# A change to a kernel

A Trainium2 kernel in raw Bass. Each change is traced through the code before it is run; then its result is given, and at the end why.

## The inputs

The reference program's inputs, by name, type and shape:

~~~text
x: float32 [1, 1024, 128]
ctx_1024: float32 [1, 6404, 128]
mask_BxSxS2_bk1: bool [1, 1024, 6404]
L0_xattn_Wq: float32 [128, 128]
L0_xattn_bq: float32 [128]
L0_xattn_Wk: float32 [128, 128]
L0_xattn_bk: float32 [128]
L0_xattn_Wv: float32 [128, 128]
L0_xattn_bv: float32 [128]
L0_xattn_Wo: float32 [128, 128]
L0_xattn_bo: float32 [128]
L0_ffn_gate_w: float32 [8, 128]
L0_ffn_w1: float32 [512, 8, 128]
L0_ffn_b1: float32 [8, 512]
L0_ffn_w2: float32 [128, 8, 512]
L0_ffn_b2: float32 [8, 128]
~~~

## The kernel

This version passes the check below. Parts that the changes do not touch are left out, as marked.

~~~python
import concourse.bass as bass
from concourse import mybir
from contextlib import ExitStack
F32 = mybir.dt.float32
BF16 = mybir.dt.bfloat16
U8 = mybir.dt.uint8
U16 = mybir.dt.uint16
I32 = mybir.dt.int32
ACT = mybir.ActivationFunctionType
ALU = mybir.AluOpType
AX = mybir.AxisListType
P = 128
S, D, H = 1024, 128, 16
HD = D // H
S2 = 6404
E, F = 8, 512
QT = S // P
FT = F // P
T = -(-S2 // P)
PAD = T * P - S2
KW = T * P
SCALE = float(HD) ** -0.5
BIG = 2.0 ** 100
EPS = 1e-5
FOLD_STEPS = 7
GATE_STEPS = 18
NC = 9
CHUNKS = -(-T // 4)
BF16_ONES = 1.0 + 0x3F80 / 2.0 ** 23
BOUND = 40.0
CTX_CUTS = [(1, 12), (12, 24), (24, 36), (36, T)]
SHIFT_ROW = 96
def build(nc, x, ctx_in, mask, Wq, bq, Wk, bk, Wv, bv, Wo, bo, gate_w, w1, b1, w2, b2, out):
    with ExitStack() as es:
        def sb(name, shape, dt):
            return es.enter_context(nc.sbuf_tensor(name, shape, dt))
        def sem(name):
            return es.enter_context(nc.semaphore(name))
        kparts_dram = nc.dram_tensor("kparts_dram", (3, P, P), BF16, kind="Internal").ap()
        qparts_dram = nc.dram_tensor("qparts_dram", (3, P, S), BF16, kind="Internal").ap()
        mask_u8 = sb("mask_u8", [P, QT, KW], U8)
        ctx_sb = sb("ctx_sb", [P, T, D], F32)
        x_sb = sb("x_sb", [P, QT, D], F32)
        arenaA = sb("arenaA", [P, 4096], F32)
        arenaB = sb("arenaB", [P, 4, 1024], F32)
        qS = sb("qS", [P, H, S], BF16)
        arenaC = sb("arenaC", [P, 1664], F32)
        wT = sb("wT", [P, 4, D], F32)
        wk_turned = sb("wk_turned", [P, D], F32)
# ... lines 50 to 59 left out
        nbig = sb("nbig", [P, P], BF16)
        maskT = sb("maskT", [P, 2, S], BF16)
        stat = sb("stat", [P, 5, QT], F32)
        keys = sb("keys", [P, 2, H, P], BF16)
        vcur = sb("vcur", [P, H, 32], F32)
        cnt4 = sb("cnt4", [P, 2, T], F32)
        tcol = sb("tcol", [64, 5], F32)
        headsel = sb("headsel", [P, H], BF16)
        bkcol = sb("bkcol", [P, 1], F32)
        norms = sb("norms", [H, 4], F32)
        shift_fill = sb("shift_fill", [P, 2 * H], BF16)
        bound = sb("bound", [1, 4], F32)
        tri = sb("tri", [64, 64], F32)
        iota_s = sb("iota_s", [64, 64], F32)
        iota_p = sb("iota_p", [64, 1], F32)
        hot = sb("hot", [64, 64], F32)
        plan = sb("plan", [1, 72], I32)
        iota_e = sb("iota_e", [P, QT * E], F32)
        peak = maskT[:, :, :].rearrange("p a q -> p (a q)").bitcast(F32)
        tmax = peak[:, 0:128].rearrange("p (h t) -> p h t", t=QT)
        rmax = peak[:, 768:896].rearrange("p (h t) -> p h t", t=QT)
        mres = peak[:, 128:384].rearrange("p (a k) -> p a k", a=2)
        mparts = peak[:, 384:576].bitcast(BF16).rearrange("p (c k) -> p c k", c=3)
        mpT = peak[:, 576:768].bitcast(BF16).rearrange("p (c k) -> p c k", c=3)
# ... lines 84 to 93 left out
        probs = [arenaB[:, k, :] for k in range(4)] + [early[:, 1024 * k:1024 * k + 1024] for k in range(4)]
# ... lines 95 to 113 left out
        after = ctx_sb[:, :, :].rearrange("p t d -> p (t d)")
# ... lines 115 to 127 left out
        bank = es.enter_context(nc.psum_tensor("bank", [P, 8, 512], F32))
        maskT_ps = bank[:, 7, :].bitcast(BF16)
        b6 = bank[:, 6, :]
        sizes = bank[:, 4:6, :].rearrange("p a (t h) -> p (a t) h", h=H)
        names = ("x_in w_in row_in gate_in b1_in b2_in w1_in w2_in ctx_in ctxpad pad const ln sqrt xnT_ps xT_sb "
                 "q_ps q_sb qw qr qzero wt_ps wt_sb wtb_ps wtb_sb and_ cs_ps cs_sb pl_ps pl_sb plan_ready m_cb "
                 "m_ct m_ctsb m_kv m_kch m_kw m_kr m_mb m_qk m_red m_max m_fin m_finT m_finsb shift cb ct ctsb kv "
                 "kch kw kr vc mb mt mc vn fold or_ qk ex pv ac u_ps u_dve cq_ps cq_sb at_ps x2s ln2 sqrt2 x2T_ps "
                 "x2T_sb lg gt gtexp gT_ps gT_sb hps hact yps yacc b2ps outs vinit sp_at pool_at dve_at pe_at hs "
                 "qn_ps kn_ps bd bd_ps bd_sqrt bd_row kones sqr cc_ps cc_sb kk_ps wk_sb s2 bias kzero vzero "
                 "kshift").split()
        s = {n: sem(n) for n in names}
        ctx_in_s = [sem(f"ctx_in{k}") for k in range(len(CTX_CUTS))]
        mask_in = [sem(f"mask_in{t}") for t in range(QT)]
        block = es.enter_context(nc.Block())
        @block.sync
        def _(sp):
# ... lines 145 to 156 left out
            sp.wait_ge(s["q_sb"], 4)
            sp.dma_start(qparts_dram.rearrange("c p q -> p c q"), qparts[:, :, :]).then_inc(s["qw"], 16)
            sp.wait_ge(s["qw"], 16)
            sp.wait_ge(s["qzero"], 2)
            for c in range(NC):
                sp.dma_start(qS[c * HD:(c + 1) * HD, :, :],
                             qparts_dram[c // 3, :, :].rearrange("(h d) q -> d h q", d=HD)).then_inc(s["qr"], 16)
            def key_rows(i, chain, written, read, used, per_tile):
                sp.wait_ge(chain, i * 4 + 4)
                sp.dma_start(kparts_dram.rearrange("c p k -> p c k"), kparts[:, :, :]).then_inc(written, 16)
                sp.wait_ge(written, i * 16 + 16)
                sp.sem_inc(s["sp_at"], 1)
                sp.wait_ge(used, i * per_tile + 1)
                sp.sem_inc(s["sp_at"], 1)
                for c in range(3):
                    sp.dma_start(keys[c * 3 * HD:(c + 1) * 3 * HD, bass.ds(i % 2, 1), :, :].rearrange("p a h k -> p (a h k)"),
                                 kparts_dram.rearrange("c (d h) k -> (c d) (h k)", h=H)).then_inc(read, 16)
            sp.wait_ge(s["plan_ready"], 1)
            n = sp.value_load(plan[0:1, 64:65], min_val=1, max_val=T)
            partial = sp.value_load(plan[0:1, 66:67], min_val=0, max_val=T)
            sp.wait_ge(s["kzero"], 1)
            sp.wait_ge(s["bias"], 1)
            sp.dma_start(keys[SHIFT_ROW:SHIFT_ROW + 1, :, :, :].rearrange("p b h k -> p (b h k)").rearrange("a (p k) -> a p k", p=P), shift_fill[:, :]).then_inc(s["kshift"], 16)
            general = sp.value_load(plan[0:1, 65:66], min_val=0, max_val=1)
            with sp.If(general):
                with sp.Fori(0, n + 1) as i:
                    key_rows(i, s["m_kch"], s["m_kw"], s["m_kr"], s["m_qk"], 16)
                sp.wait_ge(s["m_kr"], n * 48 + 48)
                sp.sem_inc(s["sp_at"], 1)
                for c in range(3):
                    sp.wait_ge(s["m_finsb"], 1)
                    sp.dma_start(qS[SHIFT_ROW + c:SHIFT_ROW + 1 + c, :, :].rearrange("a h (t q) -> a (h t) q", q=P),
                                 mpT[:, c, :]).then_inc(s["shift"], 16)
            with sp.Fori(0, n + 1) as i:
                key_rows(i, s["kch"], s["kw"], s["kr"], s["qk"], 16)
            sp.wait_ge(s["mb"], partial + 1)
            sp.sem_inc(s["sp_at"], 1)
            sp.dma_start(w1raw, w1.rearrange("(a p) e d -> p a e d", p=P)).then_inc(s["w1_in"], 16)
# ... lines 195 to 199 left out
        def _(pool):
            pool.dma_start(gate_raw[:, :], gate_w).then_inc(s["gate_in"], 16)
            pool.dma_start(b1_raw[:, :], b1).then_inc(s["b1_in"], 16)
            pool.dma_start(b2_sb[:, :], b2).then_inc(s["b2_in"], 16)
            nc.gpsimd.memset(ident[:, :], 0.0).then_inc(s["const"], 1)
            pool.wait_ge(s["const"], 1)
            nc.gpsimd.affine_select(out=ident[:, :], in_=ident[:, :], compare_op=ALU.not_equal, fill=1.0,
# ... lines 207 to 221 left out
            nc.gpsimd.iota(iota_e[:, :], [[0, QT], [1, E]], base=0, channel_multiplier=0,
                           allow_small_or_imprecise_dtypes=True).then_inc(s["const"], 1)
            nc.gpsimd.memset(mask_u8[:, :, 0:PAD], 1).then_inc(s["pad"], 1)
            nc.gpsimd.memset(ctx_sb[:, 0, :], 0.0).then_inc(s["ctxpad"], 1)
            pool.wait_ge(s["ctxpad"], 1)
            pool.dma_start(ctx_sb[PAD:P, 0, :], ctx_in[0, 0:P - PAD, :]).then_inc(s["ctx_in"], 16)
            nc.gpsimd.memset(qS[64:SHIFT_ROW, :, :].bitcast(F32), 0.0).then_inc(s["qzero"], 1)
            nc.gpsimd.memset(qS[SHIFT_ROW:P, :, :].bitcast(F32), BF16_ONES).then_inc(s["qzero"], 1)
            pool.wait_ge(s["qzero"], 2)
            nc.gpsimd.memset(keys[64:P, :, :, :].bitcast(F32), 0.0).then_inc(s["kzero"], 1)
            pool.wait_ge(s["kzero"], 1)
            nc.gpsimd.memset(vcur[:, :, :], 0.0).then_inc(s["vzero"], 1)
            pool.wait_ge(s["vzero"], 1)
            nc.gpsimd.memset(vcur[:, :, HD:HD + 1], 1.0).then_inc(s["vinit"], 1)
            for k in range(len(CTX_CUTS)):
                pool.wait_ge(ctx_in_s[k], 16)
            pool.wait_ge(s["ctx_in"], 16)
            cflat = ctx_sb[:, :, :].rearrange("p t d -> p (t d)")
            third = T // 3 * D
            nc.gpsimd.tensor_tensor(fold, cflat[:, 0:third], cflat[:, third:2 * third], ALU.add).then_inc(s["fold"], 1)
            pool.wait_ge(s["fold"], 1)
            nc.gpsimd.tensor_tensor(fold, fold, cflat[:, 2 * third:3 * third], ALU.add).then_inc(s["fold"], 1)
            w, k = T // 3, 2
            while w > 1:
# ... lines 246 to 260 left out
            def tile_in(i, cb, ct, mb, mask_used, per_tile, first):
                tile = pool.value_load(plan[0:1, bass.ds(i, 1)], min_val=0, max_val=T - 1)
                pool.wait_ge(ct, i + 1)
                nc.gpsimd.tensor_copy(cbuf[:, :], ctx_sb[:, bass.ds(tile, 1), :].rearrange("p a d -> p (a d)")).then_inc(cb, 1)
                if mb is None:
                    return
                pool.wait_ge(mask_used, i * per_tile + first)
                nc.gpsimd.tensor_copy(mbf[:, :, :], mask_u8[:, :, bass.ds(tile * P, P)]).then_inc(mb, 1)
# ... lines 269 to 280 left out
            def step(ins):
                c[0] += 1
                ins.then_inc(done, 1)
                dve.wait_ge(done, c[0])
# ... lines 285 to 298 left out
        def parts3(dve, dst, src, res, chain, base):
            nc.vector.tensor_copy(dst[0], src).then_inc(chain, 1)
            dve.wait_ge(chain, base + 1)
            nc.vector.tensor_tensor(res[0], src, dst[0], ALU.subtract).then_inc(chain, 1)
            dve.wait_ge(chain, base + 2)
            nc.vector.tensor_copy(dst[1], res[0]).then_inc(chain, 1)
            dve.wait_ge(chain, base + 3)
            nc.vector.tensor_tensor(dst[2], res[0], dst[1], ALU.subtract).then_inc(chain, 1)
        @block.vector
        def _(dve):
# ... lines 309 to 347 left out
            nc.vector.tensor_reduce(cnt4[:, 1, :], ob, axis=AX.X, op=ALU.add).then_inc(s["pl_sb"], 1)
# ... lines 349 to 353 left out
            nc.vector.tensor_scalar(tcol[0:T, 1:2], b6[0:T, 1:2], 0.5, None, ALU.is_lt).then_inc(s["pl_sb"], 1)
            dve.wait_ge(s["pl_sb"], 2)
            nc.vector.tensor_tensor(tcol[0:T, 2:3], tcol[0:T, 0:1], tcol[0:T, 1:2], ALU.subtract).then_inc(s["pl_sb"], 1)
            dve.wait_ge(s["bd_ps"], 1)
            nc.vector.tensor_reduce(norms[:, 0:2], bank[0:H, 2, 0:2 * P].rearrange("p (a k) -> p a k", a=2), axis=AX.X, op=ALU.max).then_inc(s["bd"], 1)
            dve.wait_ge(s["bd"], 3)
            nc.vector.tensor_tensor(norms[:, 2:3], norms[:, 0:1], norms[:, 1:2], ALU.mult).then_inc(s["bd"], 1)
            dve.wait_ge(s["pl_ps"], 2)
            nc.vector.tensor_tensor(tcol[0:T, 3:4], b6[0:T, 4:5], tcol[0:T, 1:2], ALU.mult).then_inc(s["pl_sb"], 1)
            dve.wait_ge(s["pl_sb"], 4)
            nc.vector.scalar_tensor_tensor(tcol[0:T, 4:5], b6[0:T, 3:4], tcol[0:T, 2:3], tcol[0:T, 3:4], ALU.mult, ALU.add).then_inc(s["pl_sb"], 1)
            dve.wait_ge(s["pl_sb"], 5)
            nc.vector.tensor_scalar(hot[0:T, :], iota_s[0:T, :], tcol[0:T, 4:5], tcol[0:T, 0:1], ALU.is_equal, ALU.mult).then_inc(s["pl_sb"], 1)
            dve.wait_ge(s["bd_ps"], 2)
            nc.vector.tensor_reduce(bound[:, 0:1], bank[0:1, 4, 0:H], axis=AX.X, op=ALU.max).then_inc(s["bd"], 1)
            dve.wait_ge(s["pl_ps"], 3)
            nc.vector.tensor_copy(plan[0:1, 0:64], b6[0:1, 64:128])
            nc.vector.tensor_copy(plan[0:1, 66:67], b6[0:1, 129:130])
            nc.vector.tensor_scalar(plan[0:1, 64:65], b6[0:1, 128:129], 1.0, None, ALU.max).then_inc(s["pl_sb"], 1)
            dve.wait_ge(s["bd_sqrt"], 1)
            nc.vector.tensor_scalar(bound[:, 2:3], bound[:, 1:2], BOUND / SCALE, None, ALU.is_le).then_inc(s["bd"], 1)
            dve.wait_ge(s["bd"], 6)
            nc.vector.tensor_scalar(plan[0:1, 65:66], bound[:, 2:3], -1.0, 1.0, ALU.mult, ALU.add).then_inc(s["bd"], 1)
            nc.vector.scalar_tensor_tensor(bound[:, 3:4], bound[:, 1:2], -1.0, bound[:, 2:3], ALU.mult, ALU.mult).then_inc(s["plan_ready"], 1)
            dve.wait_ge(s["plan_ready"], 1)
            dve.wait_ge(s["bd_row"], 1)
            nc.vector.tensor_copy(shift_fill[:, :], bank[:, 4, 64:65].broadcast_to([P, 2 * H])).then_inc(s["bias"], 1)
            n = dve.value_load(plan[0:1, 64:65], min_val=1, max_val=T)
            def turned(i, ct, ctsb):
                dve.wait_ge(ct, i + 2)
                nc.vector.tensor_copy(cT[:, :], b6[:, 0:P]).then_inc(ctsb, 1)
            def key_parts(i, kv, kch):
                dve.wait_ge(kv, i + 1)
                parts3(dve, [kparts[:, k, :] for k in range(3)], b6[:, P:2 * P], [kres[:, 0, :]], kch, i * 4)
            general = dve.value_load(plan[0:1, 65:66], min_val=0, max_val=1)
            with dve.If(general):
                nc.vector.memset(rmax[:, :, :], -4.0 * BIG).then_inc(s["m_max"], 1)
                dve.sem_inc(s["m_red"], 2)
                def key_parts_max(i):
                    turned(i, s["m_ct"], s["m_ctsb"])
                    key_parts(i, s["m_kv"], s["m_kch"])
                key_parts_max(0)
                with dve.Fori(0, n) as i:
                    for u in range(16):
                        t, hh = u // 2, u % 2
                        dve.wait_ge(s["m_qk"], i * 16 + u + 18)
                        if u == 0:
                            dve.wait_ge(s["m_max"], i + 1)
                        nc.vector.tensor_reduce(tmax[:, 8 * hh:8 * hh + 8, t], bank[:, 2 * hh:2 * hh + 2, :].rearrange("p a (h k) -> p (a h) k", k=P),
                                                axis=AX.X, op=ALU.max).then_inc(s["m_red"], 1)
                        if u == 3:
                            dve.wait_ge(s["m_kw"], i * 16 + 16)
                            key_parts_max(i + 1)
                    dve.wait_ge(s["m_red"], i * 16 + 18)
                    nc.vector.tensor_tensor(rmax[:, :, :], rmax[:, :, :], tmax[:, :, :], ALU.max).then_inc(s["m_max"], 1)
                dve.wait_ge(s["m_max"], n + 1)
                m2 = rmax[:, :, :].rearrange("p h t -> p (h t)")
                nc.vector.tensor_scalar(mres[:, 0, :], m2, -BIG / 4, -1.0, ALU.max, ALU.mult).then_inc(s["m_fin"], 1)
                dve.wait_ge(s["m_fin"], 1)
                parts3(dve, [mparts[:, k, :] for k in range(3)], mres[:, 0, :], [mres[:, 1, :]], s["m_fin"], 1)
                dve.wait_ge(s["m_finT"], 1)
                nc.vector.tensor_copy(mpT[:, :, :], bank[:, 0, 0:192].bitcast(BF16).rearrange("p (c q) -> p c q", c=3)).then_inc(s["m_finsb"], 1)
                dve.wait_ge(s["m_kr"], n * 48 + 48)
                dve.wait_ge(s["shift"], 48)
                dve.wait_ge(s["kshift"], 16)
                nc.vector.memset(keys[SHIFT_ROW:SHIFT_ROW + 3, :, :, :], 1.0).then_inc(s["kones"], 1)
                dve.wait_ge(s["m_kw"], n * 16 + 16)
                dve.sem_inc(s["dve_at"], 1)
                dve.wait_ge(s["m_mb"], n + 1)
                dve.sem_inc(s["dve_at"], 1)
            def parts(i):
                key_parts(i, s["kv"], s["kch"])
                nc.vector.tensor_copy(vnext[:, :], b6[:, 2 * P:3 * P]).then_inc(s["vn"], 1)
            def mask_in_bf16(i):
                tile = dve.value_load(plan[0:1, bass.ds(i, 1)], min_val=0, max_val=T - 1)
                dve.wait_ge(s["mt"], i + 1)
                nc.vector.tensor_copy(mbf[:, :, :], mask_u8[:, :, bass.ds(tile * P, P)]).then_inc(s["mb"], 1)
            def mask_copy(i):
                dve.wait_ge(s["mt"], i + 2)
                nc.vector.tensor_copy(maskT[:, bass.ds(i % 2, 1), :], maskT_ps.rearrange("p (a q) -> p a q", a=1)).then_inc(s["mc"], 1)
            def value_copy():
                nc.vector.tensor_copy(vcur[:, :, 0:HD], vnext[:, :].rearrange("p (h d) -> p h d", d=HD)).then_inc(s["vc"], 1)
            def add(i, k):
                dve.wait_ge(s["pv"], i * 8 + k + 5)
                dve.wait_ge(s["ac"], i * 8 + k + 2)
                a = accU[:, k // 2, 512 * (k % 2):512 * (k % 2) + 512]
                nc.vector.tensor_tensor(a, bank[:, 4 + k % 2, :], a, ALU.add).then_inc(s["ac"], 1)
            dve.sem_inc(s["ac"], 1)
            mask_in_bf16(0)
# ... lines 443 to 445 left out
            dve.wait_ge(s["vn"], 1)
            value_copy()
            mask_copy(0)
            def tile_sums(i, masks):
                for k in range(8):
                    if k == 0 and masks:
                        mask_in_bf16(i + 1)
                    if k == 1:
                        turned(i + 1, s["ct"], s["ctsb"])
                    if k == 2:
                        dve.wait_ge(s["kw"], i * 16 + 16)
                        parts(i + 1)
                    if k >= 1:
                        add(i, k - 1)
                    if k == 5 and masks:
                        mask_copy(i + 1)
                add(i, 7)
                dve.wait_ge(s["vn"], i + 2)
                value_copy()
# ... lines 465 to 479 left out
            for hf in range(2):
                dve.wait_ge(s["u_ps"], hf + 1)
                U = bank[:, 4 * hf:4 * hf + 4, :].rearrange("p t (k c) -> p (t k) c", c=32)
# ... lines 483 to 512 left out
            def step(ins):
                c[0] += 1
                ins.then_inc(s["gt"], 1)
                dve.wait_ge(s["gt"], c[0])
# ... lines 517 to 552 left out
        def _(act):
# ... lines 554 to 568 left out
            for c in range(CHUNKS + 1):
                if c < CHUNKS:
                    w = min(512, KW - 512 * c)
                    act.wait_ge(s["cc_ps"], c + 1)
                    nc.scalar.activation(ctx_cT[:, c % 2, 0:w], bank[:, c % 2, 0:w], ACT.Copy).then_inc(s["cc_sb"], 1)
                if c >= 1:
                    w = min(512, KW - 512 * (c - 1))
                    act.wait_ge(s["kk_ps"], c)
                    if c < 3:
                        act.wait_ge(s["qn_ps"], 1)
                    else:
                        act.wait_ge(s["kn_ps"], c - 2)
                    nc.scalar.activation(squares[:, (c - 1) % 2, 0:w], bank[:, 6 + (c - 1) % 2, 0:w], ACT.Square, bias=bkcol[:, :]).then_inc(s["sqr"], 1)
            act.wait_ge(s["bd"], 5)
            nc.scalar.activation(bound[:, 1:2], bound[:, 0:1], ACT.Sqrt, scale=1.02).then_inc(s["bd_sqrt"], 1)
            act.wait_ge(s["plan_ready"], 1)
            n = act.value_load(plan[0:1, 64:65], min_val=1, max_val=T)
            act.sem_inc(s["ex"], 2)
            with act.Fori(0, n) as i:
                for u in range(16):
                    act.wait_ge(s["qk"], i * 16 + u + 18)
                    act.wait_ge(s["pv"], i * 8 + u // 2 + 1)
                    nc.scalar.activation(probs[u % 8], bank[:, 2 * (u % 2):2 * (u % 2) + 2, :].rearrange("p a b -> p (a b)"),
                                         ACT.Exp, scale=SCALE).then_inc(s["ex"], 1)
            for k in range(16):
                act.wait_ge(s["wtb_ps"], k + 1)
                dst = w1T[:, k % 8, :, :] if k < 8 else w2T[:, k - 8, :, :]
                nc.scalar.activation(dst, bank[:, (2 if k < 8 else 6) + k % 2, :].rearrange("p (a b) -> p a b", a=FT), ACT.Copy).then_inc(s["wtb_sb"], 1)
                if k == 12:
                    act.wait_ge(s["ln2"], 6)
                    nc.scalar.activation(stat[:, 2, :], stat[:, 1, :], ACT.Sqrt).then_inc(s["sqrt2"], 1)
            act.wait_ge(s["gt"], 2)
# ... lines 601 to 610 left out
        def _(pe):
# ... lines 612 to 673 left out
            nc.tensor.transpose(bank[0:H, 2, P:2 * P], nmax[:, 1, :], ident[:, :]).then_inc(s["bd_ps"], 1)
            pe.wait_ge(s["pl_sb"], 3)
            mm(b6[0:T, 3:4], tri[0:T, 0:T], tcol[0:T, 2:3], start=True, stop=True)
            mm(b6[0:T, 4:5], tri[0:T, 0:T], tcol[0:T, 1:2], start=True, stop=False)
            mm(b6[0:T, 4:5], ones[0:T, 0:T], tcol[0:T, 2:3], start=False, stop=True).then_inc(s["pl_ps"], 1)
            pe.wait_ge(s["bd"], 4)
            mm(bank[0:1, 4, 0:H], norms[:, 2:3], ident[0:H, 0:H], start=True, stop=True).then_inc(s["bd_ps"], 1)
            pe.wait_ge(s["pl_sb"], 6)
            mm(b6[0:1, 64:128], iota_p[0:T, :], hot[0:T, :], start=True, stop=True)
            mm(b6[0:1, 128:129], tcol[0:T, 0:1], ones[0:T, 0:1], start=True, stop=True)
            mm(b6[0:1, 129:130], tcol[0:T, 2:3], ones[0:T, 0:1], start=True, stop=True).then_inc(s["pl_ps"], 1)
            pe.wait_ge(s["plan_ready"], 1)
            mm(bank[:, 4, 64:65], ones[0:1, 0:P], bound[0:1, 3:4], start=True, stop=True).then_inc(s["bd_row"], 1)
            pe.wait_ge(s["pl_sb"], 7)
            n = pe.value_load(plan[0:1, 64:65], min_val=1, max_val=T)
            def turn(i, cb, ct):
                pe.wait_ge(cb, i + 1)
                nc.tensor.transpose(b6[:, 0:P], cbuf[:, :], ident[:, :]).then_inc(ct, 1)
            def project(i, ctsb, kv, values):
                pe.wait_ge(ctsb, i + 1)
                mm(b6[:, P:2 * P], wk_turned[:, :], cT[:, :], start=True, stop=False)
                last = mm(b6[:, P:2 * P], bk_turned[:, :], ones[0:1, 0:P], start=False, stop=True)
                if values:
                    mm(b6[:, 2 * P:3 * P], cT[:, :], wT[:, 2, :], start=True, stop=False)
                    last = mm(b6[:, 2 * P:3 * P], ones[0:1, 0:P], brow[0:1, 2, :], start=False, stop=True)
                last.then_inc(kv, 1)
            pe.wait_ge(s["wk_sb"], 2)
            pe.wait_ge(s["qr"], 16 * NC)
            pe.wait_ge(s["kshift"], 16)
            general = pe.value_load(plan[0:1, 65:66], min_val=0, max_val=1)
            with pe.If(general):
                pe.sem_inc(s["m_ct"], 1)
                pe.sem_inc(s["m_qk"], 16)
                pe.sem_inc(s["m_qk"], 1)
                turn(0, s["m_cb"], s["m_ct"])
                project(0, s["m_ctsb"], s["m_kv"], False)
                with pe.Fori(0, n) as i:
                    pe.wait_ge(s["m_kr"], i * 48 + 48)
                    pe.wait_ge(s["m_mb"], i + 1)
                    for u in range(16):
                        t, hh = u // 2, u % 2
                        pe.wait_ge(s["m_red"], i * 16 + u + 1)
                        for a in range(2):
                            o = bank[:, 2 * hh + a, :]
                            mm(o, nbig[:, :], mbf[:, t, :].rearrange("p (a k) -> p a k", a=1).broadcast_to([P, 4, P]), start=True, stop=False)
                            for b in range(4):
                                h = 8 * hh + 4 * a + b
                                last = mm(o[:, b * P:(b + 1) * P], qS[:, h, t * P:(t + 1) * P], keys[:, bass.ds(i % 2, 1), h, :].rearrange("p a k -> p (a k)"), start=False, stop=(b == 3))
                        last.then_inc(s["m_qk"], 1)
                        if u == 3:
                            pe.wait_ge(s["m_kch"], i * 4 + 4)
                            turn(i + 1, s["m_cb"], s["m_ct"])
                            project(i + 1, s["m_ctsb"], s["m_kv"], False)
# ... lines 727 to 729 left out
                    last = nc.tensor.transpose(pt[:, c * P:(c + 1) * P], mparts[:, c, :], identb[:, :])
                last.then_inc(s["m_finT"], 1)
                pe.wait_ge(s["m_kch"], n * 4 + 4)
                pe.wait_ge(s["shift"], 48)
                pe.wait_ge(s["kones"], 1)
                pe.sem_inc(s["pe_at"], 1)
            pe.sem_inc(s["ct"], 1)
            pe.sem_inc(s["pv"], 4)
            pe.sem_inc(s["qk"], 16)
            pe.sem_inc(s["qk"], 1)
            pe.sem_inc(s["mt"], 1)
            def scores(i, u, ui, tile, hides):
                pe.wait_ge(s["ex"], i * 16 + ui + 1)
                kk = u // 2
                for a in range(2):
                    h = 4 * (kk // 2) + 2 * (u % 2) + a
                    o, cols = bank[:, 2 * (u % 2) + a, :], slice(512 * (kk % 2), 512 * (kk % 2) + 512)
                    if hides:
                        mm(o, nbig[:, :], maskT[:, bass.ds(tile % 2, 1), cols].rearrange("p a q -> p (a q)"), start=True, stop=False)
                    last = mm(o, keys[:, bass.ds(tile % 2, 1), h, :].rearrange("p a k -> p (a k)"), qS[:, h, cols], start=not hides, stop=True)
                last.then_inc(s["qk"], 1)
            def values(i, k, half):
                if half == 0:
                    pe.wait_ge(s["ex"], i * 16 + 2 * k + 4)
                    pe.wait_ge(s["ac"], i * 8 + k + 1)
                if half == 0 and k == 0:
                    pe.wait_ge(s["vc"], i + 1)
                for j in range(4):
                    q = 512 * (j % 2) + 256 * half
                    last = mm(bank[32 * j:32 * j + 32, 4 + k % 2, 256 * half:256 * half + 256], vcur[:, 4 * (k // 2) + j, :],
                              probs[(2 * k + j // 2) % 8][:, q:q + 256], start=True, stop=True, tile_position=(0, 32 * j))
                if half == 1:
                    last.then_inc(s["pv"], 1)
            def mask_turn(i):
                pe.wait_ge(s["mb"], i + 1)
                for t in range(QT):
                    last = nc.tensor.transpose(maskT_ps[:, t * P:(t + 1) * P], mbf[:, t, :], identb[:, :])
                last.then_inc(s["mt"], 1)
            turn(0, s["cb"], s["ct"])
            project(0, s["ctsb"], s["kv"], True)
            mask_turn(0)
            pe.wait_ge(s["kr"], 48)
            pe.wait_ge(s["mc"], 1)
            scores(0, 0, 0, 0, True)
            scores(0, 1, 1, 0, True)
            def tile_steps(i, hides):
                for k in range(8):
                    if k == 7:
                        pe.wait_ge(s["kr"], i * 48 + 96)
                        if hides:
                            pe.wait_ge(s["mc"], i + 2)
                    scores(i, (2 * k + 2) % 16, 2 * k + 2, i + (k == 7), hides)
                    if k >= 1:
                        values(i, k - 1, 1)
                    scores(i, (2 * k + 3) % 16, 2 * k + 3, i + (k == 7), hides)
                    values(i, k, 0)
                    if k == 7:
                        values(i, k, 1)
                    if k == 0:
                        pe.wait_ge(s["vn"], i + 1)
                        turn(i + 1, s["cb"], s["ct"])
                    if k == 1:
                        project(i + 1, s["ctsb"], s["kv"], True)
                    if k == 3 and hides:
                        mask_turn(i + 1)
# ... lines 795 to 801 left out
            def sums_turn(half):
                for t in range(4 * half, 4 * half + 4):
                    for gg in range(4):
                        last = nc.tensor.transpose(bank[:, t, gg * P:(gg + 1) * P], accU[:, gg, t * P:(t + 1) * P], ident[:, :])
                last.then_inc(s["u_ps"], 1)
# ... lines 807 to 819 left out
            def expert_weights(k0, k1):
                pe.wait_ge(s["w1_in" if k0 < E else "w2_in"], 16)
                for k in range(k0, k1):
                    if k >= 2:
                        pe.wait_ge(s["wtb_sb"], k - 1)
                    for a in range(FT):
                        src = w1raw[:, a, k, :] if k < E else w2raw[:, k - E, a * P:(a + 1) * P]
                        last = nc.tensor.transpose(bank[:, (2 if k < E else 6) + k % 2, a * P:(a + 1) * P], src, ident[:, :])
                    last.then_inc(s["wtb_ps"], 1)
# ... lines 829 to 852 left out
            def up(e):
                for k in range(2 * FT):
                    c = e * 2 * FT + k
                    if c >= 2:
                        pe.wait_ge(s["hact"], c - 1)
                    mm(bank[:, 4 + c % 2, :], w1T[:, e, k // 2, :], x2T[:, 512 * (k % 2):512 * (k % 2) + 512],
                       start=True, stop=True).then_inc(s["hps"], 1)
            def down(e):
                pe.wait_ge(s["hact"], (e + 1) * 2 * FT)
                for t in range(QT):
                    c = e * QT + t
                    if c >= 2:
                        pe.wait_ge(s["yacc"], c)
                    for a in range(FT):
                        last = mm(bank[:, 6 + t % 2, 0:P], hT[:, e % 2, a, t * P:(t + 1) * P], w2T[:, e, a, :],
                                  start=(a == 0), stop=(a == FT - 1))
                    last.then_inc(s["yps"], 1)
# ... lines 870 to 884 left out
_INS = ['x', 'ctx_1024', 'mask_BxSxS2_bk1', 'L0_xattn_Wq', 'L0_xattn_bq', 'L0_xattn_Wk', 'L0_xattn_bk', 'L0_xattn_Wv',
        'L0_xattn_bv', 'L0_xattn_Wo', 'L0_xattn_bo', 'L0_ffn_gate_w', 'L0_ffn_w1', 'L0_ffn_b1', 'L0_ffn_w2', 'L0_ffn_b2']
def kernel(**inputs):
# ... lines 888 to 893 left out
    for name in _INS:
        a = _np.ascontiguousarray(inputs[name])
        arrays[f"in_{name}_dram"] = a
        args.append(nc.dram_tensor(f"in_{name}_dram", a.shape, _mybir.dt.from_np(a.dtype), kind="ExternalInput").ap())
    args.append(nc.dram_tensor("out_0_dram", (1, S, D), F32, kind="ExternalOutput").ap())
# ... lines 899 to 902 left out
~~~

## The check

Each version is built for the chip and then run in the instruction-level simulator with its race detector on. The run must end, and the outputs must be finite and agree with the reference within bounds. A version can fail by a data race, a semaphore race, a deadlock, NaN or inf, wrong values, a read of memory that it has not written, or a refusal by the build. The simulator fills memory that was never written with NaN and refuses most reads of bytes that still belong to an earlier tile. The race detector takes semaphore waits and drains, with what follows from them, as order. Queue order serves between TensorE's matmuls and transposes, except in the row-tile case below; on another engine it does not order a compute instruction's write after an earlier compute instruction's read, whatever the distance. It also counts as data races, when nothing orders them, two engines on one PSUM bank and 32-partition quadrant, reads included; two matmuls from different row tiles of one tiling mode into one bank and quadrant; and two Pool instructions in which different Q7 cores both read or both write the same 16 partitions, the cores being counted from each operand's start partition. A wait on an engine's compute instruction covers its earlier compute instructions. Most reads of SBUF or PSUM bytes last written under another tensor's name are refused, padding included.

## Change 1, to the kernel above

~~~diff
--- before.py
+++ after.py
@@ -24,12 +24,15 @@
 EPS = 1e-5
 FOLD_STEPS = 7
 GATE_STEPS = 18
-NC = 9
+COMBOS = [(0, 0), (1, 0), (2, 0), (0, 1), (1, 1), (0, 2), (1, 2)]
+NC = 2 * len(COMBOS)
+KEY_RUNS = [(8, 3), (32, 2), (48, 2)]
+KEY_DMAS = 2 * len(KEY_RUNS)
+G = H // 2
 CHUNKS = -(-T // 4)
 BF16_ONES = 1.0 + 0x3F80 / 2.0 ** 23
 BOUND = 40.0
 CTX_CUTS = [(1, 12), (12, 24), (24, 36), (36, T)]
-SHIFT_ROW = 96
 def build(nc, x, ctx_in, mask, Wq, bq, Wk, bk, Wv, bv, Wo, bo, gate_w, w1, b1, w2, b2, out):
     with ExitStack() as es:
         def sb(name, shape, dt):
@@ -43,7 +46,7 @@
         x_sb = sb("x_sb", [P, QT, D], F32)
         arenaA = sb("arenaA", [P, 4096], F32)
         arenaB = sb("arenaB", [P, 4, 1024], F32)
-        qS = sb("qS", [P, H, S], BF16)
+        qS = sb("qS", [P, G, S], BF16)
         arenaC = sb("arenaC", [P, 1664], F32)
         wT = sb("wT", [P, 4, D], F32)
         wk_turned = sb("wk_turned", [P, D], F32)
@@ -60,15 +63,15 @@
         nbig = sb("nbig", [P, P], BF16)
         maskT = sb("maskT", [P, 2, S], BF16)
         stat = sb("stat", [P, 5, QT], F32)
-        keys = sb("keys", [P, 2, H, P], BF16)
+        keys = sb("keys", [P, G, P], BF16)
+        keys_in = sb("keys_in", [P, G, P], BF16)
         vcur = sb("vcur", [P, H, 32], F32)
         cnt4 = sb("cnt4", [P, 2, T], F32)
         tcol = sb("tcol", [64, 5], F32)
         headsel = sb("headsel", [P, H], BF16)
         bkcol = sb("bkcol", [P, 1], F32)
         norms = sb("norms", [H, 4], F32)
-        shift_fill = sb("shift_fill", [P, 2 * H], BF16)
-        bound = sb("bound", [1, 4], F32)
+        bound = sb("bound", [1, 5], F32)
         tri = sb("tri", [64, 64], F32)
         iota_s = sb("iota_s", [64, 64], F32)
         iota_p = sb("iota_p", [64, 1], F32)
@@ -76,8 +79,8 @@
         plan = sb("plan", [1, 72], I32)
         iota_e = sb("iota_e", [P, QT * E], F32)
         peak = maskT[:, :, :].rearrange("p a q -> p (a q)").bitcast(F32)
-        tmax = peak[:, 0:128].rearrange("p (h t) -> p h t", t=QT)
-        rmax = peak[:, 768:896].rearrange("p (h t) -> p h t", t=QT)
+        tmax = peak[:, 0:128].rearrange("p (w g t) -> p w g t", g=G, t=QT)
+        rmax = peak[:, 768:896].rearrange("p (w g t) -> p w g t", g=G, t=QT)
         mres = peak[:, 128:384].rearrange("p (a k) -> p a k", a=2)
         mparts = peak[:, 384:576].bitcast(BF16).rearrange("p (c k) -> p c k", c=3)
         mpT = peak[:, 576:768].bitcast(BF16).rearrange("p (c k) -> p c k", c=3)
@@ -135,7 +138,7 @@
                  "kch kw kr vc mb mt mc vn fold or_ qk ex pv ac u_ps u_dve cq_ps cq_sb at_ps x2s ln2 sqrt2 x2T_ps "
                  "x2T_sb lg gt gtexp gT_ps gT_sb hps hact yps yacc b2ps outs vinit sp_at pool_at dve_at pe_at hs "
                  "qn_ps kn_ps bd bd_ps bd_sqrt bd_row kones sqr cc_ps cc_sb kk_ps wk_sb s2 bias kzero vzero "
-                 "kshift").split()
+                 "kc m_kc").split()
         s = {n: sem(n) for n in names}
         ctx_in_s = [sem(f"ctx_in{k}") for k in range(len(CTX_CUTS))]
         mask_in = [sem(f"mask_in{t}") for t in range(QT)]
@@ -158,37 +161,38 @@
             sp.dma_start(qparts_dram.rearrange("c p q -> p c q"), qparts[:, :, :]).then_inc(s["qw"], 16)
             sp.wait_ge(s["qw"], 16)
             sp.wait_ge(s["qzero"], 2)
-            for c in range(NC):
-                sp.dma_start(qS[c * HD:(c + 1) * HD, :, :],
-                             qparts_dram[c // 3, :, :].rearrange("(h d) q -> d h q", d=HD)).then_inc(s["qr"], 16)
-            def key_rows(i, chain, written, read, used, per_tile):
+            for w in range(2):
+                for c, (_, part) in enumerate(COMBOS):
+                    row = 64 * w + 8 + HD * c
+                    sp.dma_start(qS[row:row + HD, :, :],
+                                 qparts_dram[part, :, :].rearrange("(g w d) q -> w d g q", w=2, d=HD)[w]).then_inc(s["qr"], 16)
+            def key_rows(i, chain, written, read, copied):
                 sp.wait_ge(chain, i * 4 + 4)
                 sp.dma_start(kparts_dram.rearrange("c p k -> p c k"), kparts[:, :, :]).then_inc(written, 16)
                 sp.wait_ge(written, i * 16 + 16)
                 sp.sem_inc(s["sp_at"], 1)
-                sp.wait_ge(used, i * per_tile + 1)
+                sp.wait_ge(copied, i + 1)
                 sp.sem_inc(s["sp_at"], 1)
-                for c in range(3):
-                    sp.dma_start(keys[c * 3 * HD:(c + 1) * 3 * HD, bass.ds(i % 2, 1), :, :].rearrange("p a h k -> p (a h k)"),
-                                 kparts_dram.rearrange("c (d h) k -> (c d) (h k)", h=H)).then_inc(read, 16)
+                for w in range(2):
+                    for row, parts in KEY_RUNS:
+                        sp.dma_start(keys_in[64 * w + row:64 * w + row + HD * parts, :, :],
+                                     kparts_dram.rearrange("c (d g w) k -> w (c d) g k", d=HD, w=2)[w, 0:HD * parts]).then_inc(read, 16)
             sp.wait_ge(s["plan_ready"], 1)
             n = sp.value_load(plan[0:1, 64:65], min_val=1, max_val=T)
             partial = sp.value_load(plan[0:1, 66:67], min_val=0, max_val=T)
-            sp.wait_ge(s["kzero"], 1)
-            sp.wait_ge(s["bias"], 1)
-            sp.dma_start(keys[SHIFT_ROW:SHIFT_ROW + 1, :, :, :].rearrange("p b h k -> p (b h k)").rearrange("a (p k) -> a p k", p=P), shift_fill[:, :]).then_inc(s["kshift"], 16)
             general = sp.value_load(plan[0:1, 65:66], min_val=0, max_val=1)
             with sp.If(general):
                 with sp.Fori(0, n + 1) as i:
-                    key_rows(i, s["m_kch"], s["m_kw"], s["m_kr"], s["m_qk"], 16)
-                sp.wait_ge(s["m_kr"], n * 48 + 48)
+                    key_rows(i, s["m_kch"], s["m_kw"], s["m_kr"], s["m_kc"])
+                sp.wait_ge(s["m_kr"], n * 16 * KEY_DMAS + 16 * KEY_DMAS)
                 sp.sem_inc(s["sp_at"], 1)
-                for c in range(3):
-                    sp.wait_ge(s["m_finsb"], 1)
-                    sp.dma_start(qS[SHIFT_ROW + c:SHIFT_ROW + 1 + c, :, :].rearrange("a h (t q) -> a (h t) q", q=P),
-                                 mpT[:, c, :]).then_inc(s["shift"], 16)
+                sp.wait_ge(s["m_finsb"], 1)
+                for w in range(2):
+                    for c in range(3):
+                        sp.dma_start(qS[64 * w + c:64 * w + c + 1, :, :].rearrange("a g (t q) -> a (g t) q", q=P),
+                                     mpT[64 * w:64 * w + 64, c, :]).then_inc(s["shift"], 16)
             with sp.Fori(0, n + 1) as i:
-                key_rows(i, s["kch"], s["kw"], s["kr"], s["qk"], 16)
+                key_rows(i, s["kch"], s["kw"], s["kr"], s["kc"])
             sp.wait_ge(s["mb"], partial + 1)
             sp.sem_inc(s["sp_at"], 1)
             sp.dma_start(w1raw, w1.rearrange("(a p) e d -> p a e d", p=P)).then_inc(s["w1_in"], 16)
@@ -225,11 +229,11 @@
             nc.gpsimd.memset(ctx_sb[:, 0, :], 0.0).then_inc(s["ctxpad"], 1)
             pool.wait_ge(s["ctxpad"], 1)
             pool.dma_start(ctx_sb[PAD:P, 0, :], ctx_in[0, 0:P - PAD, :]).then_inc(s["ctx_in"], 16)
-            nc.gpsimd.memset(qS[64:SHIFT_ROW, :, :].bitcast(F32), 0.0).then_inc(s["qzero"], 1)
-            nc.gpsimd.memset(qS[SHIFT_ROW:P, :, :].bitcast(F32), BF16_ONES).then_inc(s["qzero"], 1)
-            pool.wait_ge(s["qzero"], 2)
-            nc.gpsimd.memset(keys[64:P, :, :, :].bitcast(F32), 0.0).then_inc(s["kzero"], 1)
-            pool.wait_ge(s["kzero"], 1)
+            for w in range(2):
+                nc.gpsimd.memset(qS[64 * w:64 * w + 8, :, :].bitcast(F32), BF16_ONES).then_inc(s["qzero"], 1)
+                nc.gpsimd.memset(keys_in[64 * w:64 * w + 8, :, :].bitcast(F32), 0.0).then_inc(s["kzero"], 1)
+                pool.wait_ge(s["qzero"], w + 1)
+                pool.wait_ge(s["kzero"], w + 1)
             nc.gpsimd.memset(vcur[:, :, :], 0.0).then_inc(s["vzero"], 1)
             pool.wait_ge(s["vzero"], 1)
             nc.gpsimd.memset(vcur[:, :, HD:HD + 1], 1.0).then_inc(s["vinit"], 1)
@@ -368,7 +372,9 @@
             nc.vector.tensor_reduce(bound[:, 0:1], bank[0:1, 4, 0:H], axis=AX.X, op=ALU.max).then_inc(s["bd"], 1)
             dve.wait_ge(s["pl_ps"], 3)
             nc.vector.tensor_copy(plan[0:1, 0:64], b6[0:1, 64:128])
-            nc.vector.tensor_copy(plan[0:1, 66:67], b6[0:1, 129:130])
+            nc.vector.tensor_scalar(bound[:, 4:5], b6[0:1, 128:129], 0.5, None, ALU.is_lt).then_inc(s["pl_sb"], 1)
+            dve.wait_ge(s["pl_sb"], 7)
+            nc.vector.tensor_tensor(plan[0:1, 66:67], b6[0:1, 129:130], bound[:, 4:5], ALU.add)
             nc.vector.tensor_scalar(plan[0:1, 64:65], b6[0:1, 128:129], 1.0, None, ALU.max).then_inc(s["pl_sb"], 1)
             dve.wait_ge(s["bd_sqrt"], 1)
             nc.vector.tensor_scalar(bound[:, 2:3], bound[:, 1:2], BOUND / SCALE, None, ALU.is_le).then_inc(s["bd"], 1)
@@ -377,7 +383,8 @@
             nc.vector.scalar_tensor_tensor(bound[:, 3:4], bound[:, 1:2], -1.0, bound[:, 2:3], ALU.mult, ALU.mult).then_inc(s["plan_ready"], 1)
             dve.wait_ge(s["plan_ready"], 1)
             dve.wait_ge(s["bd_row"], 1)
-            nc.vector.tensor_copy(shift_fill[:, :], bank[:, 4, 64:65].broadcast_to([P, 2 * H])).then_inc(s["bias"], 1)
+            dve.wait_ge(s["kzero"], 2)
+            nc.vector.tensor_copy(keys_in[0:1, :, :].rearrange("p g k -> p (g k)"), bank[0:1, 4, 64:65].broadcast_to([1, G * P])).then_inc(s["bias"], 1)
             n = dve.value_load(plan[0:1, 64:65], min_val=1, max_val=T)
             def turned(i, ct, ctsb):
                 dve.wait_ge(ct, i + 2)
@@ -385,38 +392,46 @@
             def key_parts(i, kv, kch):
                 dve.wait_ge(kv, i + 1)
                 parts3(dve, [kparts[:, k, :] for k in range(3)], b6[:, P:2 * P], [kres[:, 0, :]], kch, i * 4)
+            def key_copy(i, read, copied):
+                dve.wait_ge(read, i * 16 * KEY_DMAS + 16 * KEY_DMAS)
+                nc.vector.tensor_copy(keys[:, :, :].bitcast(F32), keys_in[:, :, :].bitcast(F32)).then_inc(copied, 1)
             general = dve.value_load(plan[0:1, 65:66], min_val=0, max_val=1)
             with dve.If(general):
-                nc.vector.memset(rmax[:, :, :], -4.0 * BIG).then_inc(s["m_max"], 1)
+                nc.vector.memset(rmax[:, :, :, :], -4.0 * BIG).then_inc(s["m_max"], 1)
+                dve.sem_inc(s["m_kc"], 1)
                 dve.sem_inc(s["m_red"], 2)
                 def key_parts_max(i):
                     turned(i, s["m_ct"], s["m_ctsb"])
                     key_parts(i, s["m_kv"], s["m_kch"])
                 key_parts_max(0)
+                dve.wait_ge(s["bias"], 2)
+                key_copy(0, s["m_kr"], s["m_kc"])
                 with dve.Fori(0, n) as i:
                     for u in range(16):
                         t, hh = u // 2, u % 2
                         dve.wait_ge(s["m_qk"], i * 16 + u + 18)
                         if u == 0:
                             dve.wait_ge(s["m_max"], i + 1)
-                        nc.vector.tensor_reduce(tmax[:, 8 * hh:8 * hh + 8, t], bank[:, 2 * hh:2 * hh + 2, :].rearrange("p a (h k) -> p (a h) k", k=P),
+                        nc.vector.tensor_reduce(tmax[:, :, 4 * hh:4 * hh + 4, t], bank[:, 2 * hh:2 * hh + 2, :].rearrange("p w (g k) -> p w g k", k=P),
                                                 axis=AX.X, op=ALU.max).then_inc(s["m_red"], 1)
                         if u == 3:
                             dve.wait_ge(s["m_kw"], i * 16 + 16)
                             key_parts_max(i + 1)
                     dve.wait_ge(s["m_red"], i * 16 + 18)
-                    nc.vector.tensor_tensor(rmax[:, :, :], rmax[:, :, :], tmax[:, :, :], ALU.max).then_inc(s["m_max"], 1)
+                    nc.vector.tensor_tensor(rmax[:, :, :, :], rmax[:, :, :, :], tmax[:, :, :, :], ALU.max).then_inc(s["m_max"], 1)
+                    key_copy(i + 1, s["m_kr"], s["m_kc"])
                 dve.wait_ge(s["m_max"], n + 1)
-                m2 = rmax[:, :, :].rearrange("p h t -> p (h t)")
+                m2 = rmax[:, :, :, :].rearrange("p w g t -> p (w g t)")
                 nc.vector.tensor_scalar(mres[:, 0, :], m2, -BIG / 4, -1.0, ALU.max, ALU.mult).then_inc(s["m_fin"], 1)
                 dve.wait_ge(s["m_fin"], 1)
                 parts3(dve, [mparts[:, k, :] for k in range(3)], mres[:, 0, :], [mres[:, 1, :]], s["m_fin"], 1)
                 dve.wait_ge(s["m_finT"], 1)
                 nc.vector.tensor_copy(mpT[:, :, :], bank[:, 0, 0:192].bitcast(BF16).rearrange("p (c q) -> p c q", c=3)).then_inc(s["m_finsb"], 1)
-                dve.wait_ge(s["m_kr"], n * 48 + 48)
-                dve.wait_ge(s["shift"], 48)
-                dve.wait_ge(s["kshift"], 16)
-                nc.vector.memset(keys[SHIFT_ROW:SHIFT_ROW + 3, :, :, :], 1.0).then_inc(s["kones"], 1)
+                dve.wait_ge(s["m_kc"], n + 2)
+                dve.wait_ge(s["shift"], 96)
+                nc.vector.memset(keys_in[0:3, :, :], 1.0)
+                nc.vector.memset(keys_in[64:67, :, :], 1.0).then_inc(s["kones"], 1)
+                dve.wait_ge(s["kones"], 1)
                 dve.wait_ge(s["m_kw"], n * 16 + 16)
                 dve.sem_inc(s["dve_at"], 1)
                 dve.wait_ge(s["m_mb"], n + 1)
@@ -446,6 +461,9 @@
             dve.wait_ge(s["vn"], 1)
             value_copy()
             mask_copy(0)
+            dve.sem_inc(s["kc"], 1)
+            dve.wait_ge(s["bias"], 2)
+            key_copy(0, s["kr"], s["kc"])
             def tile_sums(i, masks):
                 for k in range(8):
                     if k == 0 and masks:
@@ -455,6 +473,9 @@
                     if k == 2:
                         dve.wait_ge(s["kw"], i * 16 + 16)
                         parts(i + 1)
+                    if k == 7:
+                        dve.wait_ge(s["qk"], i * 16 + 33)
+                        key_copy(i + 1, s["kr"], s["kc"])
                     if k >= 1:
                         add(i, k - 1)
                     if k == 5 and masks:
@@ -583,6 +604,10 @@
             nc.scalar.activation(bound[:, 1:2], bound[:, 0:1], ACT.Sqrt, scale=1.02).then_inc(s["bd_sqrt"], 1)
             act.wait_ge(s["plan_ready"], 1)
             n = act.value_load(plan[0:1, 64:65], min_val=1, max_val=T)
+            act.wait_ge(s["bd_row"], 1)
+            act.wait_ge(s["kzero"], 2)
+            nc.scalar.activation(keys_in[64:65, :, :].rearrange("p g k -> p (g k)"), bank[64:65, 4, 64:65].broadcast_to([1, G * P]), ACT.Copy).then_inc(s["bias"], 1)
+            nc.scalar.preload_act_table(ACT.Exp)
             act.sem_inc(s["ex"], 2)
             with act.Fori(0, n) as i:
                 for u in range(16):
@@ -684,7 +709,7 @@
             mm(b6[0:1, 129:130], tcol[0:T, 2:3], ones[0:T, 0:1], start=True, stop=True).then_inc(s["pl_ps"], 1)
             pe.wait_ge(s["plan_ready"], 1)
             mm(bank[:, 4, 64:65], ones[0:1, 0:P], bound[0:1, 3:4], start=True, stop=True).then_inc(s["bd_row"], 1)
-            pe.wait_ge(s["pl_sb"], 7)
+            pe.wait_ge(s["pl_sb"], 8)
             n = pe.value_load(plan[0:1, 64:65], min_val=1, max_val=T)
             def turn(i, cb, ct):
                 pe.wait_ge(cb, i + 1)
@@ -699,7 +724,7 @@
                 last.then_inc(kv, 1)
             pe.wait_ge(s["wk_sb"], 2)
             pe.wait_ge(s["qr"], 16 * NC)
-            pe.wait_ge(s["kshift"], 16)
+            pe.wait_ge(s["qzero"], 2)
             general = pe.value_load(plan[0:1, 65:66], min_val=0, max_val=1)
             with pe.If(general):
                 pe.sem_inc(s["m_ct"], 1)
@@ -708,7 +733,7 @@
                 turn(0, s["m_cb"], s["m_ct"])
                 project(0, s["m_ctsb"], s["m_kv"], False)
                 with pe.Fori(0, n) as i:
-                    pe.wait_ge(s["m_kr"], i * 48 + 48)
+                    pe.wait_ge(s["m_kc"], i + 2)
                     pe.wait_ge(s["m_mb"], i + 1)
                     for u in range(16):
                         t, hh = u // 2, u % 2
@@ -717,8 +742,8 @@
                             o = bank[:, 2 * hh + a, :]
                             mm(o, nbig[:, :], mbf[:, t, :].rearrange("p (a k) -> p a k", a=1).broadcast_to([P, 4, P]), start=True, stop=False)
                             for b in range(4):
-                                h = 8 * hh + 4 * a + b
-                                last = mm(o[:, b * P:(b + 1) * P], qS[:, h, t * P:(t + 1) * P], keys[:, bass.ds(i % 2, 1), h, :].rearrange("p a k -> p (a k)"), start=False, stop=(b == 3))
+                                pair, rows = 4 * hh + b, slice(64 * a, 64 * a + 64)
+                                last = mm(o[:, b * P:(b + 1) * P], qS[rows, pair, t * P:(t + 1) * P], keys[rows, pair, :], start=False, stop=(b == 3), tile_position=(64 * a, 0))
                         last.then_inc(s["m_qk"], 1)
                         if u == 3:
                             pe.wait_ge(s["m_kch"], i * 4 + 4)
@@ -730,7 +755,7 @@
                     last = nc.tensor.transpose(pt[:, c * P:(c + 1) * P], mparts[:, c, :], identb[:, :])
                 last.then_inc(s["m_finT"], 1)
                 pe.wait_ge(s["m_kch"], n * 4 + 4)
-                pe.wait_ge(s["shift"], 48)
+                pe.wait_ge(s["shift"], 96)
                 pe.wait_ge(s["kones"], 1)
                 pe.sem_inc(s["pe_at"], 1)
             pe.sem_inc(s["ct"], 1)
@@ -741,25 +766,24 @@
             def scores(i, u, ui, tile, hides):
                 pe.wait_ge(s["ex"], i * 16 + ui + 1)
                 kk = u // 2
+                g, cols = 2 * (kk // 2) + u % 2, slice(512 * (kk % 2), 512 * (kk % 2) + 512)
+                if hides:
+                    for a in range(2):
+                        mm(bank[:, 2 * (u % 2) + a, :], nbig[:, :], maskT[:, bass.ds(tile % 2, 1), cols].rearrange("p a q -> p (a q)"), start=True, stop=False)
                 for a in range(2):
-                    h = 4 * (kk // 2) + 2 * (u % 2) + a
-                    o, cols = bank[:, 2 * (u % 2) + a, :], slice(512 * (kk % 2), 512 * (kk % 2) + 512)
-                    if hides:
-                        mm(o, nbig[:, :], maskT[:, bass.ds(tile % 2, 1), cols].rearrange("p a q -> p (a q)"), start=True, stop=False)
-                    last = mm(o, keys[:, bass.ds(tile % 2, 1), h, :].rearrange("p a k -> p (a k)"), qS[:, h, cols], start=not hides, stop=True)
+                    rows = slice(64 * a, 64 * a + 64)
+                    last = mm(bank[:, 2 * (u % 2) + a, :], keys[rows, g, :], qS[rows, g, cols], start=not hides, stop=True, tile_position=(64 * a, 0))
                 last.then_inc(s["qk"], 1)
-            def values(i, k, half):
-                if half == 0:
-                    pe.wait_ge(s["ex"], i * 16 + 2 * k + 4)
-                    pe.wait_ge(s["ac"], i * 8 + k + 1)
-                if half == 0 and k == 0:
+            def values(i, k):
+                pe.wait_ge(s["ex"], i * 16 + 2 * k + 4)
+                pe.wait_ge(s["ac"], i * 8 + k + 1)
+                if k == 0:
                     pe.wait_ge(s["vc"], i + 1)
                 for j in range(4):
-                    q = 512 * (j % 2) + 256 * half
-                    last = mm(bank[32 * j:32 * j + 32, 4 + k % 2, 256 * half:256 * half + 256], vcur[:, 4 * (k // 2) + j, :],
-                              probs[(2 * k + j // 2) % 8][:, q:q + 256], start=True, stop=True, tile_position=(0, 32 * j))
-                if half == 1:
-                    last.then_inc(s["pv"], 1)
+                    q = 512 * (j % 2)
+                    last = mm(bank[32 * j:32 * j + 32, 4 + k % 2, :], vcur[:, 4 * (k // 2) + j, :],
+                              probs[(2 * k + j // 2) % 8][:, q:q + 512], start=True, stop=True, tile_position=(0, 32 * j))
+                last.then_inc(s["pv"], 1)
             def mask_turn(i):
                 pe.wait_ge(s["mb"], i + 1)
                 for t in range(QT):
@@ -768,23 +792,19 @@
             turn(0, s["cb"], s["ct"])
             project(0, s["ctsb"], s["kv"], True)
             mask_turn(0)
-            pe.wait_ge(s["kr"], 48)
+            pe.wait_ge(s["kc"], 2)
             pe.wait_ge(s["mc"], 1)
             scores(0, 0, 0, 0, True)
             scores(0, 1, 1, 0, True)
             def tile_steps(i, hides):
                 for k in range(8):
                     if k == 7:
-                        pe.wait_ge(s["kr"], i * 48 + 96)
+                        pe.wait_ge(s["kc"], i + 3)
                         if hides:
                             pe.wait_ge(s["mc"], i + 2)
                     scores(i, (2 * k + 2) % 16, 2 * k + 2, i + (k == 7), hides)
-                    if k >= 1:
-                        values(i, k - 1, 1)
                     scores(i, (2 * k + 3) % 16, 2 * k + 3, i + (k == 7), hides)
-                    values(i, k, 0)
-                    if k == 7:
-                        values(i, k, 1)
+                    values(i, k)
                     if k == 0:
                         pe.wait_ge(s["vn"], i + 1)
                         turn(i + 1, s["cb"], s["ct"])
~~~

### Trace

1. Hunks in order.
- Constants: `NC` = 14, `KEY_DMAS` = 6, `G` = 8; `SHIFT_ROW` goes.
- `qS` becomes [128, 8, 1024]; `keys` becomes one slot [128, 8, 128]; new `keys_in`; `shift_fill` goes; `bound` gains column 4.
- `tmax` and `rmax` are viewed as (w g t).
- Semaphores: `kshift` out, `kc` and `m_kc` in.
- SP: 14 `qS` loads, 6 key loads into `keys_in` gated by `copied`, 6 shift DMAs.
- Pool: memsets of rows 0:8 and 64:72 of `qS` and `keys_in`.
- DVE plan: one more `pl_sb` increment; `plan[66]` gains `bound[4]`.
- DVE writes `keys_in[0:1]` from bank 4; `key_copy` is added in both loops.
- ACT writes `keys_in[64:65]` from bank 4 and preloads the Exp table.
- PE: waits renumbered; score matmuls become 64-row tiles; `values` writes 512 columns at once.

2. Are all rows written before `key_copy` reads 128 partitions? Per half, the memset covers rows 0:8 and `KEY_RUNS` covers 8:32, 32:48 and 48:64. The `qS` rows are `64*w+8+8c`, c = 0..6, so 8:64, and the memset covers 0:8. No row is missing. Key parts by block are 0,1,2,0,1,0,1 and the query parts in `COMBOS` are 0,0,0,1,1,2,2, which match the pairs. Only the (2,1) and (2,2) terms of the nine products are dropped, and they are among the smallest. `keys` is first written by `key_copy(0)` under its own name, and PE waits `kc >= 2`.

3. Head layout of the keys. The old view was `(d h)`. The new `(d g w)` gives h = 2g + w, and the query view `(g w d)` agrees. In `scores`, old h = 4(kk//2) + 2(u%2) + a; the new g = 2(kk//2) + u%2 with w = a gives the same h. `values` reads `probs[(2k + j//2) % 8]` at 512(j%2) for head 4(k//2) + j, so the indices agree.

4. Pool memsets. `qS[0:8]` and `keys_in[0:8]` both start at their operand's first core. The pair for w = 1 follows waits on `qzero >= 1` and `kzero >= 1`. `qzero` ends at 2, which SP and PE wait for. The `vcur` memset follows `kzero >= 2`. No two cores meet unordered.

5. Bank 4, column 64, with two readers. DVE reads `bank[0:1, 4, 64:65]` in quadrant 0 and ACT reads `bank[64:65, 4, 64:65]` in quadrant 2. Both wait `bd_row >= 1` and `kzero >= 2`. The Trainium skill, PSUM — Partial Sum Buffer, states that different quadrants of one bank run clean. DVE's earlier read `bank[0:1, 4, 0:H]` is also in quadrant 0. Is ACT's read ordered before PE rewrites bank 4 in `values(0,0)`? DVE waits `bias >= 2`, then `key_copy(0)` raises `kc` to 2, and PE waits `kc >= 2`. `bias` gets one increment from each engine and is waited only at 2, so that wait is unambiguous. Start partitions 0 and 64 are quadrant starts.

6. The `kc` chain in the main loop. SP trip 0 waits `kc >= 1` (DVE's `sem_inc`) and issues 6 DMAs, so `kr` = 96. `key_copy(0)` waits 96 and makes `kc` = 2. SP trip 1 waits 2, so `keys_in` has been read before it is rewritten, and `kr` cannot pass 96 early. In tile i at k = 7, DVE waits `qk >= 16i + 33`. `qk` starts at 17 and score ui of tile i leaves 18 + 16i + ui. The value 16i + 33 is ui = 15, issued at PE k = 6, which is the last reader of tile i's keys. `key_copy(i+1)` waits `kr >= 96i + 192` and makes `kc` = i + 3, which PE waits for at k = 7. On the last trip i = n−1, `key_copy(n)` meets SP trip n of `Fori(0, n+1)`.

7. Can that wait cycle? PE k = 6 issues ui 14 and 15 before `values(i,6)`. Earlier, `values(i,5)` needs `ac >= 8i + 6`. `ac` starts at 1 and `add(i,k)` leaves 8i + k + 2, so this is `add(i,4)` at DVE k = 5, ahead of k = 7. ui 15 needs `ex >= 16i + 16`, which is exp 13, and exp 13 needs `pv >= 8i + 7`. `pv` starts at 4, so this is `values(i,2)`. SP trip i+1 needs `kch` from `parts(i+1)` at DVE k = 2. `add(i,6)` needs `pv >= 8i + 11`, which is `values(i,6)`, ahead of PE's k = 7 wait. There is no cycle.

8. Is the `kc` wait unambiguous? The `sem_inc` and the copy's increment are tied through SP and `kr`. PE has seen only `kc >= i + 2` when `kc` = i + 3 is produced. `kc` = i + 4 needs `qk` from scores behind PE's wait, so the order holds. SP's wait for i + 1 precedes the DMAs that allow i + 2.

9. The `pl_sb` count. The increments are 1 (`cnt4`), 2, 3, 4, 5 and 6 (`hot`); then the new `is_lt` gives 7 and the `max` gives 8. `dve.wait_ge(pl_sb, 7)` orders the read of `bound[4]`. PE's wait at 8 is the old 7 shifted by one. The printed `dve.wait_ge(pl_sb, 2)` after the `is_lt` on `tcol` fits this count. The `tensor_tensor` takes one PSUM input and one SBUF input, both on partition 0. The write of `plan[66]` is covered by the later `plan_ready` increment. With any live tile the added term is 0.

10. Row tiles in `scores`. Row tile 0 writes bank 2(u%2) and row tile 64 writes bank 2(u%2)+1, so each bank always receives the same row tile of the 64-row mode: a = 0 goes to banks 0 and 2, a = 1 to banks 1 and 3. The check's rule on two row tiles of one tiling mode in one bank is not met. The `nbig` matmul is a full-array one with `start=True` into each bank, and the tiled matmul accumulates onto it. This pair belongs to two tiling modes. The Trainium skill, TensorE: Matmul & The Clock Gate, states that matmuls start and end in program order. It also requires the tile position to match the operands' start partitions: rows 64a give (64a, 0), and the output starts at partition 0. The exposure is the check's phrase "except in the row-tile case below", should it be read across modes. `values` writes 512 fp32 columns, one bank, with column tiles in separate quadrants.

11. The general branch. Bank 2hh + a holds w = a and pairs 4hh + b, which matches `tmax[:, :, 4hh:4hh+4, t]`. `key_copy(i+1)` follows `m_red >= 16i + 18`, and the last reduce waited `m_qk >= 16i + 33`, so PE has finished with `keys`. PE waits `m_kc >= i + 2`. The ones memsets wait `m_kc >= n + 2`, the last copy, and `kones` is waited on DVE before the main `key_copy(0)`. `shift` totals 96, and `mpT[64w:64w+64]` holds (g t) for half w. The main SP trip 0 waits for `kc >= 1`, a sequencer increment that lies behind that same `m_kc` wait.

12. Removed waits. SP lost `kzero` and `bias`; its DMAs into `keys_in` touch rows 8:64 and 72:128 only, disjoint from those writers. `kshift` has no remaining printed use. SBUF use shrinks: `qS` by 16 KiB and the keys by 4 KiB.

13. Left-out lines. The loop drivers and the definition of `mm` are not printed, and `preload_act_table` is a name on which the Trainium skill does not say anything.

14. Weighing. The printed lines show no certain race, cycle or unwritten read. The riskiest new access is the overwrite of the single `keys` buffer, closed by `dve.wait_ge(s["qk"], i * 16 + 33)` and `pe.wait_ge(s["kc"], i + 3)`. Next comes the full-array matmul followed by a row-tiled one in the same bank, which rests on queue order across modes. A build refusal is the smaller risk. The forecast is a pass.

Verdict before the run: it passes the check (chance of passing: 62 in 100).

### Result

The version passed the check. It also gave the right result on a Trainium2 chip.

## Why change 1 passed

A near version failed with a data race:

~~~text
RaceCondition: Serialization hazard (Pool instruction with Q7 core 0 writing SBUF partitions 64-79 then Pool instruction with Q7 core 4 writing SBUF partitions 64-79): the earlier instruction is Pool instruction #26 and engine Pool is only synchronized with Pool instructions through #21 when the current instruction issues; two Q7 cores both reading, or both writing, the same 16 SBUF partitions at the same time can corrupt data and hang the Pool engine (seen on trn2 hardware). Make the Pool engine wait for the earlier instruction's completion before it issues the current one.
Earlier instruction:
[cut]
~~~

From that version to this one:

~~~diff
--- before.py
+++ after.py
@@ -233,4 +233,6 @@
                 nc.gpsimd.memset(qS[64 * w:64 * w + 8, :, :].bitcast(F32), BF16_ONES).then_inc(s["qzero"], 1)
                 nc.gpsimd.memset(keys_in[64 * w:64 * w + 8, :, :].bitcast(F32), 0.0).then_inc(s["kzero"], 1)
+                pool.wait_ge(s["qzero"], w + 1)
+                pool.wait_ge(s["kzero"], w + 1)
             nc.gpsimd.memset(vcur[:, :, :], 0.0).then_inc(s["vzero"], 1)
             pool.wait_ge(s["vzero"], 1)
~~~

The riskiest place is the new Pool memset loop. The deciding rule comes from the message: two Q7 cores both writing the same 16 partitions, with no wait between them, is a hazard. Cores are counted from each operand's start partition.

On trip w = 1, `qS[64:72]` and `keys_in[64:72]` start at partition 64, so core 0 writes the group 64-79. The next instruction, `nc.gpsimd.memset(vcur[:, :, :], 0.0)`, starts at 0, so core 4 writes 64-79. The message's pair, core 0 (#26) then core 4, is one of the w = 1 memsets and the `vcur` memset: Pool was synchronized only through #21, and the added waits order no other pair of cores on 64-79. The Trainium skill, GPSIMD Engine Reference, states that consecutive Pool instructions are no barrier between cores; the hazard is real on trn2.

In the passing version, `pool.wait_ge(s["qzero"], w + 1)` and `pool.wait_ge(s["kzero"], w + 1)` reach 2 on trip 1, so both memsets complete before `vcur` is touched. Within a trip both memsets use core 0 and do not conflict. The original kernel was protected the same way: `keys[64:P]` started at 64 and `pool.wait_ge(s["kzero"], 1)` preceded the `vcur` memset.

The single `keys` buffer is held by `dve.wait_ge(s["qk"], i * 16 + 33)` and `pe.wait_ge(s["kc"], i + 3)`; no version without them is shown.

The trace in hindsight. Step 4 decided it: "The `vcur` memset follows `kzero >= 2`" is the wait the near version lacked, though the step did not name cores 0 and 4 on 64-79. Step 6 recounts correctly. Step 7 miscounts `ac`: `add(i, k)` itself waits `ac >= 8i + k + 2` before it increments, so it leaves 8i + k + 3 (a second starting increment must lie in left-out lines), and `ac >= 8i + 6` is `add(i,3)` at DVE k = 4, not `add(i,4)` at k = 5. Its conclusion, no cycle, stands.

The result settles two doubts: the full-array matmul followed by a row-tiled one in one bank (step 10) and `preload_act_table` (step 13) passed the check, and the chip result was right.

Resting on left-out lines: step 3's key layout `(d h)` depends on `wk_turned`; step 9's `pl_sb` numbering 1 to 6 skips unprinted lines; step 6's last trip assumes the unprinted loop drivers.

To carry over. When a change adds Pool instructions whose operands start at a partition other than 0, count the Q7 cores from each start partition. Check that a completion wait stands before the next Pool instruction that writes the same 16 partitions from another core.
